# A change to a kernel

A Trainium2 kernel in raw Bass. Each change is traced through the code before it is run; then its result is given, and at the end why.

## The inputs

From the reference program:

~~~python
kernel_name = 'mk_adaln_attn_ffn_d1_seqx_r4_2db937'
~~~

The reference program's inputs, by name, type and shape:

~~~text
x: float32 [32, 64, 1024]
cond_128: float32 [32, 128]
fside_S_0: float32 [64]
L0_cond_W0: float32 [128, 128]
L0_cond_b0: float32 [128]
L0_cond_W1: float32 [128, 128]
L0_cond_b1: float32 [128]
L0_cond_W2: float32 [128, 8]
L0_cond_b2: float32 [8]
L0_cond_weight: float32 [8, 64, 64, 1]
L0_cond_bias_k: float32 [8, 64]
L0_attn_w_attn: float32 [3072, 1024]
L0_attn_w_proj: float32 [1024, 1024]
L0_attn_adapter_wte: float32 [10, 1024]
L0_attn_gating: float32 [1]
L0_cond2_weight: float32 [64, 16, 9]
L0_cond2_c_weight: float32 [64, 128]
L0_ffn_W_base: float32 [1024, 1024]
L0_ffn_b_base: float32 [1024]
L0_ffn_W_router: float32 [8, 1024]
L0_ffn_A: float32 [8, 16, 1024]
L0_ffn_B: float32 [8, 1024, 16]
~~~

## The kernel

This version passes the check below. Parts that the changes do not touch are left out, as marked.

~~~python
from contextlib import ExitStack
import numpy as np
import concourse.bass as bass
from concourse import mybir
F32 = mybir.dt.float32
F32R = mybir.dt.float32r
U32 = mybir.dt.uint32
ALU = mybir.AluOpType
ACT = mybir.ActivationFunctionType
AX = mybir.AxisListType.X
ds = bass.ds
P = 128
NB, NC, L = 32, 64, 1024
TOK = NB * NC
HD = 32
GH = P // HD
NG = L // P
UT = 512
NU = TOK // UT
UB = UT // NC
UP = UB // 2
KC = L // P
NP = NB // 2
NA = 10
# ... lines 25 to 28 left out
KW = 2 * NC + 2 * NA
PH = 8
CONV = NC // CG
NF = L + NE * RANK + NE
# ... lines 33 to 36 left out
Q_, K_, V_ = 0, 1, 2
# ... lines 38 to 40 left out
def wait(eng, sem, value):
    if not isinstance(value, int) or value > 0:
        eng.wait_ge(sem, value)
def split_passes(hi_l, lo_l, hi_r, lo_r):
    return ((hi_l, hi_r), (hi_l, lo_r), (lo_l, hi_r))
class Space:
    def __init__(self, nc, prefix, at):
        self.nc, self.prefix, self.at = nc, prefix, at
# ... lines 49 to 55 left out
def mixing(nc, ctx, d, psum, z, z_f, z_raw, ctx_dram, aggb_dram, first_weights, places):
    wst, whi, wlo, whi_f, w_first, w_hi, w_lo = first_weights
    tiny_at, small_at, aggT_at, x_at, aggb_at = places
    bank = [psum[:, 512 * i:512 * (i + 1)] for i in range(8)]
    small_bank, turned_bank, agg_psum = bank[7], bank[3], bank[5:7]
    def sem(name):
        return ctx.enter_context(nc.semaphore(name))
    sb = Space(nc, "m", tiny_at).take
    mlp = sb("mlp", [P, sum(MLP_COLS)])
    condT, w0, b0, w1, b1, w2, cwT = split_columns(mlp, MLP_COLS)
# ... lines 66 to 72 stand in the diff
    attT = sb("attT", [NM, NB])
    biask = sb("biask", [NM, NC])
    aggb_rows = sb("aggb_rows", [NB, NC])
    sb = Space(nc, "m", small_at).take
    mix = sb("mix", [P, sum(MIX_COLS)])
    mixw, pick = split_columns(mix, MIX_COLS)
    h0 = sb("h0", [P, NB])
# ... lines 80 to 85 stand in the diff
    aggb = [Space(nc, "m", at).take(f"aggb{u}", [P, UT]) for u, at in enumerate(aggb_at)]
    mlp_in = sem("m_mlp_in")
    consts = sem("m_consts")
    ones_set = sem("m_ones_set")
    ctx_mm = sem("m_ctx_mm")
    ctx_set = sem("m_ctx_set")
    ctx_out = sem("m_ctx_out")
    cleared = sem("m_cleared")
# ... lines 94 to 97 left out
    att_turned = sem("m_att_turned")
    att_spread = sem("m_att_spread")
    attT_copied = sem("m_attT_copied")
# ... lines 101 to 106 stand in the diff
    x_in = [sem(f"m_x_in{j}") for j in range(NX)]
    z_mm = sem("m_z_mm")
    z_sum = sem("m_z_sum")
    z_hi = sem("m_z_hi")
    z_lo = sem("m_z_lo")
    NCONST = 5
    HALVES = ((0, UP), (UP, NP))
    def slot_bank(i, half):
        return bank[(0, 1, 2, 4)[2 * (i % 2) + half]]
# ... lines 116 to 122 left out
    class Sync:
        def load_x(sp, i):
            if i >= NX:
                sp.wait_ge(z_mm, i - NX + 1)
            sp.dma_start(xbuf[i % NX][:], d["x"][2 * i:2 * i + 2].rearrange("b c l -> (b c) l")).then_inc(x_in[i % NX], 16)
        def load_w(sp, x):
            sp.dma_start(wst[:, :, x, :], d["wqkvT"][0][:, :, x, :]).then_inc(w_first[x], 16)
        def begin(sp):
# ... lines 131 to 134 left out
            sp.dma_start(ident[:], d["ident"][0:NB, 0:NB]).then_inc(consts, 16)
            sp.dma_start(biask[:], d["biask"]).then_inc(consts, 16)
            Sync.load_x(sp, 0)
            Sync.load_w(sp, K_)
            Sync.load_x(sp, 1)
            sp.wait_ge(ctx_set, 1)
# ... lines 141 to 153 stand in the diff
            pe.matmul(small_bank[:, 0:NB], w0, condT, start=True, stop=True).then_inc(mlp_mm, 1)
            pe.matmul(turned_bank[0:NB, 2 * NB:2 * NB + NC], condT, cwT, start=True, stop=True).then_inc(ctx_mm, 1)
            pe.wait_ge(mlp_act, 1)
            pe.matmul(small_bank[:, 64:64 + NB], w1, h0[:], start=True, stop=True).then_inc(mlp_mm, 1)
# ... lines 158 to 160 left out
            pe.matmul(small_bank[0:NB, 128:128 + NM], h1[:], w2, start=True, stop=False)
            pe.matmul(small_bank[0:NB, 128:128 + NM], ones[0:1, 0:NB], b2[:], start=False, stop=True).then_inc(mlp_mm, 1)
            pe.wait_ge(soft, 5)
            pe.matmul(turned_bank[:, 0:NB], att_wide[:].rearrange("b o k -> b (o k)"), ident[:], start=True, stop=True
                      ).then_inc(att_turned, 1)
            pe.wait_ge(attT_copied, 1)
            pe.matmul(small_bank[0:NB, 256:256 + NC], attT[:], biask[:], start=True, stop=True).then_inc(aggb_mm, 1)
            pe.wait_ge(att_spread, 1)
            for n in range(OB):
                for b in range(2):
                    mm = pe.matmul(agg_psum[n // 2][NC * b:NC * (b + 1), 256 * (n % 2):256 * (n % 2 + 1)],
                                   mixw[:, n * NC:(n + 1) * NC], att_sel[:, b, :, :].rearrange("p o i -> p (o i)"),
# ... lines 173 to 178 stand in the diff
            pe.wait_ge(x_in[i % NX], 16 * (i // NX + 1))
            wait(pe, z_sum, i - 1)
            for c in range(KC):
                mm = pe.matmul(slot_bank(i, c // 4)[:, (c % 4) * P:(c % 4 + 1) * P], xbuf[i % NX][:, c * P:(c + 1) * P],
                               aggT[:, i, :, :].rearrange("p b o -> p (b o)"), start=True, stop=True)
            mm.then_inc(z_mm, 1)
    class Scalar:
        def begin(act):
            for n, (h, b) in enumerate(((h0, b0), (h1, b1))):
                act.wait_ge(mlp_mm, n + 1)
                act.activation(h[:], small_bank[:, 64 * n:64 * n + NB], ACT.Gelu, bias=b[:, 0:1]).then_inc(mlp_act, 1)
            act.wait_ge(soft, 2)
            act.activation(att[:], att[:], ACT.Exp).then_inc(soft_exp, 1)
            act.wait_ge(att_turned, 1)
            act.activation(attT[:], turned_bank[0:NM, 0:NB], ACT.Copy).then_inc(attT_copied, 1)
            act.wait_ge(aggb_mm, 1)
            act.activation(aggb_rows[:], small_bank[0:NB, 256:256 + NC], ACT.Copy).then_inc(aggb_copied, 1)
            Scalar.weight_hi(act, K_)
            act.wait_ge(agg_mm, 1)
            act.wait_ge(cleared, 1)
# ... lines 199 to 204 stand in the diff
        def high(act, i):
            act.wait_ge(z_sum, i + 1)
            act.activation(z_place(z, i, 0), raw_place(i), ACT.Copy).then_inc(z_hi, 1)
    class Vector:
        def begin(dve):
            dve.memset(ones[:], 1.0).then_inc(ones_set, 1)
            dve.wait_ge(consts, 16 * NCONST)
            dve.wait_ge(ctx_mm, 1)
            dve.tensor_tensor(ctx_bias[:], turned_bank[0:NB, 2 * NB:2 * NB + NC], fside[:], ALU.add).then_inc(ctx_set, 1)
            dve.wait_ge(mlp_mm, 3)
            dve.reduce_max(stat[:, 0:1], small_bank[0:NB, 128:128 + NM], AX).then_inc(soft, 1)
            dve.wait_ge(soft, 1)
            dve.tensor_scalar(att[:], small_bank[0:NB, 128:128 + NM], stat[:, 0:1], None, ALU.subtract).then_inc(soft, 1)
# ... lines 218 to 222 left out
            dve.tensor_scalar(att_wide[:], att[:].rearrange("b (a k) -> b a k", a=1).broadcast_to([NB, P // NM, NM]),
                              stat[:, 2:3], None, ALU.mult).then_inc(soft, 1)
            dve.wait_ge(att_turned, 1)
            dve.wait_ge(attT_copied, 1)
            dve.tensor_tensor(
                att_sel[:],
# ... lines 229 to 234 stand in the diff
            for i0, i1 in HALVES:
                for b in range(2):
                    agg_copy(dve.tensor_copy, 1, b, i0, i1).then_inc(agg_copied[1], 1)
        def weight_lo(dve, x):
            dve.wait_ge(w_hi[x], 1)
            dve.tensor_tensor(wlo[:, :, x, :], wst[:, :, x, :], whi_f[:, :, x, :], ALU.subtract).then_inc(w_lo[x], 1)
        def add(dve, i):
            dve.wait_ge(z_mm, i + 1)
            dve.wait_ge(aggb_in[i // UP], 16)
            bias = aggb[i // UP][:, i % UP * P:(i % UP + 1) * P].rearrange("p (a t) -> p a t", a=1)
            if i % 2 == 0:
                dve.tensor_tensor(raw_place(i), psum[:, 0:1024].rearrange("p (c t) -> p c t", t=P),
                                  bias.broadcast_to([P, KC, P]), ALU.add).then_inc(z_sum, 1)
            else:
                for half in range(2):
                    add = dve.tensor_tensor(raw_place(i)[:, 4 * half:4 * half + 4, :],
                                            slot_bank(i, half).rearrange("p (c t) -> p c t", t=P),
                                            bias.broadcast_to([P, 4, P]), ALU.add)
                add.then_inc(z_sum, 1)
        def low(dve, i):
            dve.wait_ge(z_hi, i + 1)
            dve.tensor_tensor(z_place(z, i, 1), raw_place(i), z_place(z_f, i, 0), ALU.subtract).then_inc(z_lo, 1)
    def clear(pool):
        pool.memset(aggT[:], 0.0).then_inc(cleared, 1)
    return (Sync, clear, Tensor, Scalar, Vector), ctx_out, z_mm, z_sum, z_lo
def program(nc, d, psum, z, zbase, y_dram, x1_dram, ctx_dram, aggb_dram, weights, out):
    wst, whi, wlo, whi_f, w_first, w_in, w_hi, w_lo = weights
    bank = [psum[:, 512 * i:512 * (i + 1)] for i in range(8)]
    with ExitStack() as ctx:
        def sem(name):
            return ctx.enter_context(nc.semaphore(name))
# ... lines 266 to 274 left out
        wfhi = [front.take(f"wfhi{i}", [P, NF], F32R) for i in range(KC - 1)]
        front.at = zbase + NU * Z
        wf_raw = [front.take(f"wf_raw{i}", [P, NF]) for i in range(KC)]
        wflo = [alias(f"wflo{i}", raw, [P, NF]) for i, raw in enumerate(wf_raw)]
        wfhi.append(front.take(f"wfhi{KC - 1}", [P, NF], F32R))
        yst = over.take("yst", [P, KC, P])
        yhi = over.take("yhi", [P, KC, P], F32R)
        ylo = over.take("ylo", [P, KC, P], F32R)
        xt = over.take("xt", [P, L])
        x1 = over.take("x1", [P, L])
        x1b = over.take("x1b", [P, L])
        osb = over.take("osb", [P, L])
# ... lines 287 to 292 stand in the diff
        wte2 = adapters.take("wte2", [P, KC * 2 * NA + P - 2 * NA], F32R)
        wte2_parts = wte2[:, 0:KC * 2 * NA].rearrange("p (c b a) -> p c b a", b=2, a=NA)
        adapters.at = max(adapters.at, front.at)
        both = Space(nc, "", adapters.at)
        ident = both.take("ident", [P, P])
        bbase = both.take("bbase", [P, L])
        toep = both.take("toep", [P, CONV, 2, P])
        iota = both.take("iota", [P, NE])
        x8 = both.take("x8", [P, 2 * CONV, L // PH + 1])
        attn = Space(nc, "a", both.at)
        sb = attn.take
        kbd = sb("kbd", [P, UB, KW])
        kbd_pad = sb("kbd_pad", [P, UB * (2 * 2 * NC - KW)])
        qr = sb("qr", [P, UT])
# ... lines 307 to 314 left out
        vbd = sb("vbd", [P, UP, 2, 2, 2 * HD])
        prob = [sb(f"prob{t}", [P, 8, NC]) for t in range(2)]
        pT = [sb(f"pT{t}", [P, UP, P]) for t in range(2)]
# ... lines 318 to 331 left out
        NCTX = 2
        ctxb = [sb(f"ctxb{i}", [P, P]) for i in range(NCTX)]
        pairs = Space(nc, "f", both.at)
# ... lines 335 to 340 stand in the diff
        hwTlo = sb("hwTlo", [P, P], F32R)
        lg = sb("lg", [P, NE])
        top = sb("top", [P, 8])
# ... lines 344 to 346 left out
        loraB = sb("loraB", [P, L])
        loraBhi = sb("loraBhi", [P, L], F32R)
        loraBlo = sb("loraBlo", [P, L], F32R)
        assert attn.at <= nc.sbuf_usable_end and pairs.at <= nc.sbuf_usable_end
        bS, bY, bQ, bK, bV = bank[0:4], bank[4], bank[5], bank[6], bank[7]
        bAT, bPT, bAD = bS[0], bS[1:3], bS[3]
        SW = 2 * P
# ... lines 354 to 356 left out
        bF, bC, bP, bT = psum[:, 0:3 * 512], psum[:, 3 * 512:5 * 512], psum[:, 5 * 512:7 * 512], psum[:, 7 * 512:8 * 512]
        CW = 388
        cuts = [(512 * i, CW * i, min(CW * (i + 1), NF)) for i in range(3)]
        HID = 512 * 2 + L - 2 * CW
        consts = sem("a_consts")
        cleared = sem("a_cleared")
        wte_hi = sem("a_wte_hi")
        wte_lo = sem("a_wte_lo")
        mm_done = {Q_: sem("a_q_mm"), K_: sem("a_k_mm"), V_: sem("a_v_mm")}
        turned = {Q_: sem("a_q_turned"), K_: sem("a_k_turned")}
        rotated = {Q_: sem("a_q_rotated"), K_: sem("a_k_rotated")}
# ... lines 368 to 371 left out
        vbd_set = sem("a_vbd_set")
# ... lines 373 to 383 left out
        ashifted = sem("a_ashifted")
# ... lines 385 to 401 left out
        y_copied = sem("a_y_copied")
        y_out = sem("a_y_out")
        NCONST, NCLEAR, NFCONST = 10, 4, 3
# ... lines 405 to 412 left out
        ctxb_in = [sem(f"f_ctxb_in{i}") for i in range(NCTX)]
        y_in = sem("f_y_in")
        y_hi = sem("f_y_hi")
# ... lines 416 to 421 stand in the diff
        loraB_in = sem("f_loraB_in")
        x8_in = sem("f_x8_in")
        conv_mm = sem("f_conv_mm")
        conv_set = sem("f_conv_set")
        c_hi = sem("f_c_hi")
        c_lo = sem("f_c_lo")
        ffn_mm = sem("f_ffn_mm")
# ... lines 429 to 434 left out
        lora_lo = sem("f_lora_lo")
        hwT_hi = sem("f_hwT_hi")
        hwT_set = sem("f_hwT_set")
# ... lines 438 to 443 stand in the diff
            return t.manual_sbuf_range[0]
        parts, ctx_out, z_mm, z_sum, z_lo = mixing(
# ... lines 446 to 452 stand in the diff
        def first(g, u):
            return isinstance(g, int) and g == 0 and u == 0
        def last(g):
            return isinstance(g, int) and g == NG - 1
        def refill(g, u):
            return u == NU - 1 and not last(g)
# ... lines 459 to 472 stand in the diff
                sp.dma_start(dst[:], d[src]).then_inc(fconsts, 16)
            def store_y(g, u):
                sp.wait_ge(y_copied, NU * g + u + 1)
# ... lines 476 to 479 left out
            def load_ctx(p):
                if p >= NCTX:
                    sp.wait_ge(conv_set, 2 * (p - NCTX + 1))
                sp.dma_start(ctxb[p % NCTX][:], ctx_dram[:, ds(p * P, P)].broadcast_to([P, P])).then_inc(ctxb_in[p % NCTX], 16)
# ... lines 484 to 486 left out
            def load_x(p):
                wait(sp, x1_set, p)
                sp.dma_start(xt[:], d["x"][ds(p * 2, 2)].rearrange("b c l -> (b c) l")).then_inc(x_in, 16)
            def early(u):
                if u == 1:
                    sp.wait_ge(mm_done[V_], NU * (NG - 1) + 1)
                    for c in range(KC):
                        sp.dma_start(wp_raw[:, c, :], d["wprojT"][c]).then_inc(wp_in, 16)
                if u == NU - 1:
                    sp.wait_ge(mm_done[V_], NU * NG - 1)
                    sp.wait_ge(y_out, 16 * (NU * (NG - 1) + 1))
# ... lines 498 to 515 left out
            def put_aside(p):
                sp.wait_ge(x1_set, p + 1)
                sp.dma_start(x1_dram[ds(p, 1)].rearrange("a t l -> (a t) l"), x1[:]).then_inc(x1_out, 16)
            def spread(p):
                sp.wait_ge(x1_out, 16 * (p + 1))
                wait(sp, conv_mm, 2 * p)
                for f in range(PH):
                    q, u = (f - TAPS // 2) % PH, int(f < TAPS // 2)
# ... lines 524 to 529 stand in the diff
            for n in range(NG * NU):
                unit_step(n // NU, n % NU)
            for i in range(2, KC - 1):
                sp.wait_ge(mm_done[V_], NU * NG)
# ... lines 534 to 536 left out
            load_x(1)
            spread(0)
            sp.wait_ge(proj_mm, 2)
            load_wf(KC - 1)
            store_y(NG - 1, NU - 1)
# ... lines 542 to 544 left out
            def pair_step(p, ahead):
                if ahead >= 2:
# ... lines 547 to 553 stand in the diff
                    put_aside(p + 2)
                    spread(p + 2)
# ... lines 556 to 570 stand in the diff
                pool.tensor_tensor(x1b[:].rearrange("p (m q) -> p q m", q=PH), x1[:].rearrange("p (q m) -> p q m", q=PH),
                                   bbase[:].rearrange("p (m q) -> p q m", q=PH), ALU.add).then_inc(x1b_set, 1)
            def pair_step(p, ahead):
                if ahead >= 1:
                    add_bias(p + 1)
            pool.wait_ge(aprobs, 2 * NG * NU)
            add_bias(0)
            for p in range(NP):
                pair_step(p, min(3, NP - 1 - p))
        @block.tensor
        def _(pe):
            mix_tensor.begin(pe)
            def attend_scores(m, groups):
                pe.wait_ge(rotated[Q_], m + 1)
# ... lines 585 to 587 left out
                wait(pe, ashifted, m)
                pe.wait_ge(akbd_set, groups)
                pe.wait_ge(avs_set, groups)
                for s in range(UP):
                    for b in range(2):
                        for t in range(2):
                            heads = slice(2 * HD * t, 2 * HD * (t + 1))
                            at = (s % 2) * SW
                            mm = pe.matmul(bS[2 * t + s // 2][NC * b:NC * b + NC, at:at + KW],
                                           qr[heads, (2 * s + b) * NC:(2 * s + b + 1) * NC],
                                           kbd[heads, 2 * s + b, :], start=True, stop=True)
                            if s == UP - 1 and b == 1:
                                mm.then_inc(scores, 1)
# ... lines 601 to 613 left out
            def attend_values(m, groups):
                y = y_bank(m)
                pe.wait_ge(aT_copied, m + 1)
                pe.wait_ge(avbd_set, groups)
                wait(pe, y_copied, m)
                pe.matmul(y[:], avbd[:], aT[:], start=True, stop=True)
                pe.wait_ge(vbd_set, m + 1)
                pe.wait_ge(pT_copied, 2 * m + 2)
                for s in range(UP):
                    for b in range(2):
                        for hp in range(2):
                            mm = pe.matmul(y[2 * HD * hp:2 * HD * (hp + 1), (2 * s + b) * NC:(2 * s + b + 1) * NC],
                                           vbd[:, s, b, hp, :], pT[hp][:, s, NC * b:NC * b + NC],
                                           start=False, stop=True, skip_group_check=True)
                mm.then_inc(y_mm, 1)
# ... lines 629 to 632 left out
            def project_chunk(x, dst, g, u, c):
# ... lines 634 to 637 left out
                for i, (w, zs) in enumerate(split_passes(whi, wlo, z[:, u, 0, c, :], z[:, u, 1, c, :])):
                    mm = pe.matmul(dst, w[:, c, x, :], zs,
# ... lines 640 to 650 left out
            def project_adapter(g, n):
                pe.wait_ge(wte_lo, 1)
                pe.wait_ge(w_lo[V_], g + 1)
                wait(pe, ashifted, n)
                for c in range(KC):
                    for i, w in enumerate((whi, wlo)):
                        mm = pe.matmul(bAD[:, 0:2 * P], wte2[:, c * 2 * NA:c * 2 * NA + P],
                                       w[:, c, K_:V_ + 1, :].rearrange("p x c -> p (x c)"),
                                       start=(c == 0 and i == 0), stop=(c == KC - 1 and i == 1))
                mm.then_inc(akv_mm, 1)
            def unit_step(g, u):
# ... lines 662 to 671 left out
                wait(pe, turned[Q_], n)
                project_qkv(Q_, bQ, g, u)
# ... lines 674 to 677 left out
                wait(pe, vbd_set, n)
                project_qkv(V_, bV, g, u)
                if att:
                    attend_values(n - 1, groups)
# ... lines 682 to 694 stand in the diff
            def convolve(p):
                pe.wait_ge(x8_in, 16 * PH * (p + 1))
                wait(pe, conv_set, 2 * p)
                for b in range(2):
                    for g in range(CONV):
                        for j in range(2):
                            o = 512 * b + P * g
                            mm = pe.matmul(bC[:, o:o + P], x8[:, CONV * b + g, j:j + P], toep[:, g, j, :],
                                           start=(j == 0), stop=(j == 1))
                    mm.then_inc(conv_mm, 1)
            def last_layer(p, columns, c):
                if isinstance(p, int) and p == 0:
# ... lines 707 to 713 stand in the diff
                        at, n0, n1 = cuts[k]
                        mm = pe.matmul(bF[:, at:at + n1 - n0], a[:, c, :], w[c][:, n0:n1],
                                       start=(c == 0 and i == 0), stop=(c == KC - 1 and i == 2))
                        if c == KC - 1 and i == 2 and k == 2:
                            mm.then_inc(hidden_mm, 1)
                        if c == KC - 1 and i == 2 and k == 1:
                            mm.then_inc(ffn_mm, 1)
            def turn_hidden(p):
# ... lines 722 to 738 stand in the diff
                for i in range(AHEAD):
                    mix_tensor.mix(pe, i)
                pe.wait_ge(z_lo, UP)
                i = AHEAD
                for x, dst in ((K_, bK), (Q_, bQ), (V_, bV)):
                    for c in range(KC):
                        project_chunk(x, dst, 0, 0, c)
                        if c % 2 and i < NP:
                            mix_tensor.mix(pe, i)
                            i += 1
                    if x == Q_:
                        project_adapter(0, 0)
            first_step()
            for n in range(1, NG * NU):
                unit_step(n // NU, n % NU)
            m = NG * NU - 1
            pe.wait_ge(turned[Q_], NG * NU)
            pe.wait_ge(turned[K_], NG * NU)
# ... lines 757 to 792 stand in the diff
        def _(act):
            mix_scalar.begin(act)
            for i in range(UP):
# ... lines 796 to 802 stand in the diff
            mix_scalar.weight_hi(act, V_)
            for i in range(UP + 3, NP - 5):
                mix_scalar.high(act, i)
            def split_hi(x, g, n):
                act.wait_ge(w_in, 16 * g)
                wait(act, mm_done[x], n)
                if x != Q_:
                    wait(act, akv_mm, g)
                act.activation(whi[:, :, x, :], wst[:, :, x, :], ACT.Copy).then_inc(w_hi[x], 1)
            def attend_exp(m):
                for t in range(2):
                    act.wait_ge(shifted, 2 * m + t + 1)
                    act.activation(prob[t][:], prob[t][:], ACT.Exp, scale=SCALE).then_inc(exped, 1)
                act.wait_ge(ashifted, m + 1)
                act.activation(atmp[:], atmp[:], ACT.Exp, scale=ASCALE).then_inc(aexped, 1)
            def attend_copies(m):
                act.wait_ge(a_tr, m + 1)
                wait(act, y_mm, m)
                act.activation(aT[:], bAT[:], ACT.Copy).then_inc(aT_copied, 1)
                for t, src in enumerate(bPT):
                    act.wait_ge(p_tr, 2 * m + t + 1)
                    act.activation(pT[t][:].rearrange("p s q -> p (s q)"), src[:], ACT.Copy).then_inc(pT_copied, 1)
            def y_copy(m):
                act.wait_ge(y_mm, m + 1)
                wait(act, y_out, 16 * m)
                act.activation(ysb[:], y_bank(m)[:], ACT.Copy).then_inc(y_copied, 1)
            def wproj_hi(c0, c1):
                for c in range(c0, c1):
                    act.wait_ge(mm_done[V_], NU * (NG - 1) + 2)
                    act.wait_ge(wp_in, 16 * KC)
                    act.activation(wphi[:, c, :], wp_raw[:, c, :], ACT.Copy).then_inc(wp_hi, 1)
            def wffn_hi(i0, i1):
                for i in range(i0, i1):
                    act.wait_ge(mm_done[V_], NU * NG)
                    act.wait_ge(wf_in[i], 16)
                    act.activation(wfhi[i][:], wf_raw[i][:], ACT.Copy).then_inc(wf_hi_set, 1)
            def split_y(p):
                act.wait_ge(y_in, 16 * (p + 1))
                wait(act, proj_mm, y_free(p))
                if p == 1:
# ... lines 843 to 852 stand in the diff
                act.activation(rs[:, 1:2], rs[:, 0:1], ACT.Exp).then_inc(route_exp, 1)
                act.wait_ge(hw_tr, p + 1)
                wait(act, lora_mm, 2 * p)
                act.activation(hwThi[:], bT[:, 0:P], ACT.Copy).then_inc(hwT_hi, 1)
            def unit_step(g, u):
# ... lines 858 to 868 left out
                for h in range(GH):
                    cp = act.activation(kbd[HD * h:HD * (h + 1), :, h % 2 * NC:(h % 2 + 1) * NC],
                                        kr[HD * h:HD * (h + 1), :].rearrange("p (b k) -> p b k", k=NC), ACT.Copy)
# ... lines 872 to 874 left out
                if n == 0:
                    for i in range(NP - 5, NP - 2):
                        mix_scalar.high(act, i)
                if u == 0:
                    act.wait_ge(akv_mm, g + 1)
# ... lines 880 to 887 stand in the diff
                    split_hi(Q_, g + 1, n + 1)
                if u == 0:
                    act.wait_ge(ak_tr, g + 1)
                    wait(act, scores, 2 * n)
                    for h in range(GH):
                        at = 2 * NC + h % 2 * NA
                        cp = act.activation(kbd[HD * h:HD * (h + 1), :, at:at + NA],
# ... lines 895 to 900 stand in the diff
                if refill(g, u):
                    split_hi(V_, g + 1, n + 1)
                if att:
# ... lines 904 to 909 stand in the diff
                            vbd[NC * h:NC * (h + 1), :, b, :, HD * h:HD * (h + 1)],
                            bV[NC * b:NC * (b + 1), :].rearrange("p (s a h e) -> p s a h e", s=UP, a=2, h=2)[:, :, :, h, :],
                            ACT.Copy)
                cp.then_inc(vbd_set, 1)
            for n in range(NG * NU):
                unit_step(n // NU, n % NU)
            m = NG * NU - 1
# ... lines 917 to 926 left out
            act.activation(loraBhi[:], loraB[:], ACT.Copy).then_inc(lora_hi, 1)
# ... lines 928 to 936 left out
        def _(dve):
# ... lines 938 to 973 left out
            def attend_softmax(m):
# ... lines 975 to 1007 left out
                dve.tensor_scalar(astat[:, 2, :], astat[:, 2, :], gate[:, 0:1], None, ALU.mult).then_inc(agated, 1)
                dve.wait_ge(agated, m + 1)
                wait(dve, a_tr, m)
                dve.tensor_tensor(atmp[:], atmp[:], aspread(2), ALU.mult).then_inc(aweighted, 1)
# ... lines 1012 to 1016 left out
                dve.tensor_tensor(parts[:, 1], flat, parts[:, 0].bitcast(F32), ALU.subtract).then_inc(aprobs, 1)
# ... lines 1018 to 1023 left out
            def wffn_lo(i):
                dve.wait_ge(wf_hi_set, i + 1)
                dve.tensor_tensor(wflo[i][:], wf_raw[i][:], wfhi[i][:].bitcast(F32), ALU.subtract).then_inc(wf_lo, 1)
            def split_y(p):
                dve.wait_ge(y_hi, p + 1)
                wait(dve, proj_mm, y_free(p))
                if p == 1:
                    dve.wait_ge(mm_done[V_], NU * NG)
                dve.tensor_tensor(y_hi_lo[p][1][:], yst[:], y_hi_lo[p][0][:].bitcast(F32), ALU.subtract).then_inc(y_lo, 1)
            def residual(p):
                dve.wait_ge(proj_mm, p + 1)
# ... lines 1035 to 1045 stand in the diff
                    dve.wait_ge(conv_mm, 2 * p + b + 1)
                    dve.tensor_tensor(
                        ct[:, :, tokens].rearrange("p q (g o) -> p g q o", g=CONV),
                        bC[:, 512 * b:512 * (b + 1)].rearrange("p (g q o) -> p g q o", g=CONV, q=PH),
# ... lines 1050 to 1057 stand in the diff
                def then(ins):
                    ins.then_inc(route, 1)
                    count[0] += 1
                    dve.wait_ge(route, base + count[0])
                dve.wait_ge(hidden_mm, p + 1)
                dve.tensor_copy(lg[:], bF[:, HID + P:HID + P + NE]).then_inc(route, 1)
                count[0] += 1
                then(dve.max(top[:], bF[:, HID + P:HID + P + NE]))
                dve.tensor_tensor(rs[:, 0:1], top[:, 1:2], top[:, 0:1], ALU.subtract).then_inc(route, 1)
# ... lines 1067 to 1081 left out
                dve.tensor_tensor(hw[:].rearrange("p (e r) -> p e r", r=RANK),
                                  bF[:, HID:HID + P].rearrange("p (e r) -> p e r", r=RANK),
                                  we[:, 2, :].rearrange("p (e a) -> p e a", a=1).broadcast_to([P, NE, RANK]),
                                  ALU.mult).then_inc(hw_set, 1)
                dve.wait_ge(hwT_hi, p + 1)
                wait(dve, lora_mm, 2 * p)
                dve.tensor_tensor(hwTlo[:], bT[:, 0:P], hwThi[:].bitcast(F32), ALU.subtract).then_inc(hwT_set, 1)
            def finish(p):
                dve.wait_ge(lora_mm, 2 * p + 1)
                dve.wait_ge(x1b_set, p + 1)
                wait(dve, stored, 16 * p)
                dve.tensor_tensor(osb[:, 2 * CW:L], bF[:, 1024:HID], x1b[:, 2 * CW:L], ALU.add).then_inc(hidden_free, 1)
                dve.wait_ge(lora_mm, 2 * p + 2)
# ... lines 1095 to 1100 stand in the diff
                    mix_on(UP + 1, UP + 2)
                    mix_vector.weight_lo(dve, Q_)
                    mix_on(UP + 2, UP + 4)
# ... lines 1104 to 1110 stand in the diff
                if n == 0:
                    mix_on(NP - 5, NP - 1)
# ... lines 1113 to 1120 stand in the diff
                    split_lo(K_, g + 1, n + 1)
                    split_lo(Q_, g + 1, n + 1)
                    split_lo(V_, g + 1, n + 1)
                if u == 0:
                    dve.wait_ge(akbd_set, g + 1)
                    wait(dve, avbd_set, g)
                    dve.tensor_tensor(avs[:], bAD[:, AVS:AVS + P], amask[:], ALU.mult).then_inc(avs_set, 1)
                    dve.wait_ge(avs_set, g + 1)
                    dve.tensor_scalar(avh[:], avs[:], alow[:, 0:1], None, ALU.mult).then_inc(avh_set, 1)
                    dve.wait_ge(avh_set, g + 1)
                    wait(dve, y_mm, n)
                    dve.tensor_tensor(avbd[:], avs[:], avh[:].bitcast(F32), ALU.subtract).then_inc(avbd_set, 1)
# ... lines 1133 to 1137 left out
            for n in range(NG * NU):
                unit_step(n // NU, n % NU)
            split_y(1)
            for i in range(3):
                wffn_lo(i)
            residual(0)
# ... lines 1144 to 1152 stand in the diff
            dve.tensor_tensor(loraBlo[:], loraB[:], loraBhi[:].bitcast(F32), ALU.subtract).then_inc(lora_lo, 1)
            def pair_step(p, ahead):
# ... lines 1155 to 1166 stand in the diff
                pair_step(p, min(3, NP - 1 - p))
ROUTE_EXP, ROUTE_ALL = 3, 12
def build(nc, d, out):
    y_dram = nc.dram_tensor("y_scratch", (NP, P, NG, P), F32).ap()
    ctx_dram = nc.dram_tensor("ctx_scratch", (1, TOK), F32).ap()
    aggb_dram = nc.dram_tensor("aggb_scratch", (1, TOK), F32).ap()
    x1_dram = nc.dram_tensor("x1_scratch", (NP, P, L), F32).ap()
    with ExitStack() as ctx:
        psum = ctx.enter_context(nc.psum_tensor("psum", [P, 8 * 512], F32))
# ... lines 1176 to 1181 left out
        w_first = {x: ctx.enter_context(nc.semaphore(f"w_first{x}")) for x in (Q_, K_, V_)}
        w_his = {x: ctx.enter_context(nc.semaphore(f"w_hi_set{x}")) for x in (Q_, K_, V_)}
        w_los = {x: ctx.enter_context(nc.semaphore(f"w_lo_set{x}")) for x in (Q_, K_, V_)}
# ... lines 1185 to 1247 left out
~~~

## The check

Each version is built for the chip and then run in the instruction-level simulator with its race detector on. The run must end, and the outputs must be finite and agree with the reference within bounds. A version can fail by a data race, a semaphore race, a deadlock, NaN or inf, wrong values, a read of memory that it has not written, or a refusal by the build. The simulator fills memory that was never written with NaN and refuses most reads of bytes that still belong to an earlier tile.

## Change 1, to the kernel above

~~~diff
--- before.py
+++ after.py
@@ -66,7 +66,7 @@
     fside = sb("fside", [NB, NC])
     ctx_bias = sb("ctx_bias", [NB, NC])
     b2 = sb("b2", [1, NM])
-    ones = sb("ones", [1, NB])
+    ones = sb("ones", [UB, P])
     ident = sb("ident", [NB, NB])
     att = sb("att", [NB, NM])
     stat = sb("stat", [NB, 4])
@@ -80,6 +80,7 @@
     h1 = sb("h1", [P, NB])
     att_wide = sb("att_wide", [NB, P // NM, NM])
     att_sel = sb("att_sel", [P, 2, P // NM, NP])
+    aggb_diag = sb("aggb_diag", [UB, UB, NC])
     aggT = Space(nc, "m", aggT_at).take("aggT", [P, NP, 2, NC])
     NX = len(x_at)
     xbuf = [Space(nc, "m", at).take(f"x{j}", [P, L]) for j, at in enumerate(x_at)]
@@ -101,6 +102,8 @@
     aggb_mm = sem("m_aggb_mm")
     aggb_copied = sem("m_aggb_copied")
     aggb_out = sem("m_aggb_out")
+    aggb_spread = sem("m_aggb_spread")
+    aggb_wide = sem("m_aggb_wide")
     aggb_in = [sem(f"m_aggb_in{u}") for u in range(NU)]
     agg_mm = sem("m_agg_mm")
     agg_copied = [sem(f"m_agg_copied{q}") for q in range(2)]
@@ -141,13 +144,12 @@
             sp.dma_start(ctx_dram.rearrange("a (b o) -> (a b) o", o=NC), ctx_bias[:]).then_inc(ctx_out, 16)
             sp.wait_ge(aggb_copied, 1)
             sp.dma_start(aggb_dram.rearrange("a (b o) -> (a b) o", o=NC), aggb_rows[:]).then_inc(aggb_out, 16)
-            Sync.load_x(sp, 2)
+            for i in range(2, NX):
+                Sync.load_x(sp, i)
             sp.wait_ge(aggb_out, 16)
-            for u in range(NU):
+            for u in range(1, NU):
                 sp.dma_start(aggb[u][:], aggb_dram[:, u * UT:(u + 1) * UT].broadcast_to([P, UT])).then_inc(aggb_in[u], 16)
-                if u == 0:
-                    Sync.load_w(sp, Q_)
-            Sync.load_w(sp, V_)
+            Sync.load_w(sp, Q_)
     class Tensor:
         def begin(pe):
             pe.wait_ge(mlp_in, 16)
@@ -173,6 +175,10 @@
                                    start=True, stop=True)
                 if n % 2:
                     mm.then_inc(agg_mm, 1)
+            pe.wait_ge(aggb_spread, 1)
+            pe.wait_ge(ctx_set, 1)
+            pe.matmul(turned_bank[:], ones[:], aggb_diag[:].rearrange("p b o -> p (b o)"), start=True, stop=True
+                      ).then_inc(aggb_wide, 1)
         def mix(pe, i):
             for q in range(2):
                 pe.wait_ge(agg_copied[q], 2 if i < UP else 4)
@@ -199,6 +205,9 @@
             for i0, i1 in HALVES:
                 for b in range(2):
                     agg_copy(lambda o, i: act.activation(o, i, ACT.Copy), 0, b, i0, i1).then_inc(agg_copied[0], 1)
+                if i0 == 0:
+                    act.wait_ge(aggb_wide, 1)
+                    act.activation(aggb[0][:], turned_bank[:], ACT.Copy).then_inc(aggb_in[0], 16)
         def weight_hi(act, x):
             act.wait_ge(w_first[x], 16)
             act.activation(whi[:, :, x, :], wst[:, :, x, :], ACT.Copy).then_inc(w_hi[x], 1)
@@ -229,6 +238,11 @@
                 turned_bank[:, 0:NB].rearrange("p (i b a) -> p b a i", b=2, a=1).broadcast_to([P, 2, P // NM, NP]),
                 pick.rearrange("p (b o a) -> p b o a", b=1, a=1).broadcast_to([P, 2, P // NM, NP]), ALU.mult
                 ).then_inc(att_spread, 1)
+            dve.wait_ge(aggb_mm, 1)
+            dve.tensor_tensor(aggb_diag[:],
+                              small_bank[0:UB, 256:256 + NC].rearrange("p (a o) -> p a o", a=1).broadcast_to([UB, UB, NC]),
+                              ident[0:UB, 0:UB].rearrange("p (b a) -> p b a", a=1).broadcast_to([UB, UB, NC]), ALU.mult
+                              ).then_inc(aggb_spread, 1)
             Vector.weight_lo(dve, K_)
             dve.wait_ge(agg_mm, 2)
             dve.wait_ge(cleared, 1)
@@ -287,6 +301,7 @@
         ct = over.take("ct", [P, KC, P])
         assert over.at == zbase + 3 * Z
         y_hi_lo = [(yhi, ylo)] * NP
+        c_hi_lo = [None] * (NP - 1) + [(yhi, ylo)]
         y_hi_lo[1] = tuple(alias(f"y{part}_next", w[KC - 1], [P, KC, P]) for part, w in (("hi", wfhi), ("lo", wf_raw)))
         adapters_at = zbase + NU * Z + 3 * KC * 3 * P * 4
         adapters = Space(nc, "a", adapters_at)
@@ -335,6 +350,7 @@
         sb = pairs.take
         chi = sb("chi", [P, KC, P], F32R)
         clo = sb("clo", [P, KC, P], F32R)
+        c_hi_lo[0:NP - 1] = [(chi, clo)] * (NP - 1)
         assert pairs.at == both.at + UB * GH * NC * 4
         hw = sb("hw", [P, P])
         hwThi = sb("hwThi", [P, P], F32R)
@@ -416,6 +432,7 @@
         y_lo = sem("f_y_lo")
         x_in = sem("f_x_in")
         proj_mm = sem("f_proj_mm")
+        x1_half = sem("f_x1_half")
         x1_set = sem("f_x1_set")
         x1b_set = sem("f_x1b_set")
         x1_out = sem("f_x1_out")
@@ -438,6 +455,7 @@
         lora_mm = sem("f_lora_mm")
         hidden_free = sem("f_hidden_free")
         out_set = sem("f_out_set")
+        part_set = sem("f_part_set")
         stored = sem("f_stored")
         bank_free = (out_set, out_set, hidden_free)
         def place(t):
@@ -446,7 +464,7 @@
             nc, ctx, d, psum, z, z[:, :, :, :, :].bitcast(F32),
             [Space(nc, "f", zbase + u * Z + Z // 2).take(f"z_raw{u}", [P, KC, UT]) for u in range(NU)], ctx_dram, aggb_dram,
             (wst, whi, wlo, whi_f, w_first, w_hi, w_lo),
-            (place(kbd_pad), place(qr), place(bbase), [place(t) for t in (x8, prob[0], pT[0])],
+            (place(kbd_pad), place(qr), place(bbase), [place(t) for t in (x8, prob[0], pT[0], vbd)],
              [place(t) for t in (vT, aprob, aT, ysb)]))
         mix_sync, mix_clear, mix_tensor, mix_scalar, mix_vector = parts
         block = ctx.enter_context(nc.Block())
@@ -459,14 +477,18 @@
         def y_free(p):
             return {1: 0, 2: 1}.get(p, p)
         def y_bank(m):
-            return bY if m < NG * NU - 1 else bV
+            return bY if m < NG * NU - 1 else bK
+        def proj_banks(p):
+            return (bV, bQ) if p == 1 else (bQ, bK)
         @block.sync
         def _(sp):
             mix_sync.begin(sp)
+            mix_sync.load_x(sp, 4)
             for dst, src in ((wte, "wteT"), (cosT, "cos"), (sinT, "sin"), (mask, "mask"), (ident, "ident"),
                              (gate, "gate"), (asel, "asel"), (amask, "amask"), (afold, "afold"), (alow, "alow")):
                 sp.dma_start(dst[:], d[src]).then_inc(consts, 16)
-            for i in range(3, NP):
+            mix_sync.load_w(sp, V_)
+            for i in range(5, NP):
                 mix_sync.load_x(sp, i)
             sp.wait_ge(z_mm, NP)
             for dst, src in ((iota, "iota"), (bbase, "bbase"), (toep, "toep")):
@@ -524,6 +546,11 @@
                     sp.dma_start(x8[CG * f:CG * (f + 1), :, u:u + L // PH],
                                  x1_dram[ds(p, 1)].rearrange("a (g c) (q m) -> (a c) g q m", c=CG, q=PH)[:, :, q, :]
                                  ).then_inc(x8_in, 16)
+            def store_last():
+                for i, k in enumerate((2, 0, 1)):
+                    n0, n1 = cuts[k][1], min(cuts[k][2], L)
+                    sp.wait_ge(part_set, i + 1)
+                    sp.dma_start(out[NB - 2:NB].rearrange("b c l -> (b c) l")[:, n0:n1], osb[:, n0:n1]).then_inc(stored, 16)
             def store_out(p):
                 sp.wait_ge(out_set, p + 1)
                 sp.dma_start(out[ds(p * 2, 2)].rearrange("b c l -> (b c) l"), osb[:]).then_inc(stored, 16)
@@ -547,7 +574,10 @@
                     load_x(p + 2)
                 if ahead >= 3:
                     load_y(p + 3)
-                store_out(p)
+                if ahead >= 1:
+                    store_out(p)
+                else:
+                    store_last()
                 if p + NCTX < NP:
                     load_ctx(p + NCTX)
                 if ahead >= 2:
@@ -556,15 +586,16 @@
             for p in range(NP):
                 pair_step(p, min(3, NP - 1 - p))
             sp.wait_ge(y_out, 16 * NG * NU)
-            sp.wait_ge(stored, 16 * NP)
+            sp.wait_ge(stored, 16 * (NP + 2))
         @block.gpsimd
         def _(pool):
             mix_clear(pool)
             pool.memset(wte2[:].bitcast(F32), 0.0).then_inc(cleared, 1)
-            for t in (kbd, vbd):
-                pool.memset(t[:], 0.0).then_inc(cleared, 1)
+            pool.memset(kbd[:], 0.0).then_inc(cleared, 1)
             pool.wait_ge(z_sum, 2 * UP)
             pool.memset(aprob[:].bitcast(F32), 0.0).then_inc(cleared, 1)
+            pool.wait_ge(z_mm, NP)
+            pool.memset(vbd[:], 0.0).then_inc(cleared, 1)
             def add_bias(p):
                 pool.wait_ge(x1_set, p + 1)
                 wait(pool, out_set, p)
@@ -682,13 +713,16 @@
             def project_out(p, c0, c1):
                 if c0 == 0:
                     pe.wait_ge(y_lo, p + 1)
-                    wait(pe, x1_set, p)
+                    if p == 1:
+                        pe.wait_ge(x1_half, 1)
+                    else:
+                        wait(pe, x1_set, p)
                 for c in range(c0, c1):
                     if p == 0:
                         pe.wait_ge(wp_lo, c + 1)
                     for i, (y, w) in enumerate(split_passes(*y_hi_lo[p], wphi, wplo)):
                         for n in range(2):
-                            mm = pe.matmul(bP[:, n * 512:(n + 1) * 512], y[:, c, :], w[:, c, n * 512:(n + 1) * 512],
+                            mm = pe.matmul(proj_banks(p)[n], y[:, c, :], w[:, c, n * 512:(n + 1) * 512],
                                            start=(c == 0 and i == 0), stop=(c == KC - 1 and i == 2))
                 if c1 == KC:
                     mm.then_inc(proj_mm, 1)
@@ -707,7 +741,7 @@
                     pe.wait_ge(wf_lo, c + 1)
                 if c == 0:
                     pe.wait_ge(c_lo, 2 * (p + 1))
-                for i, (a, w) in enumerate(split_passes(chi, clo, wfhi, wflo)):
+                for i, (a, w) in enumerate(split_passes(*c_hi_lo[p], wfhi, wflo)):
                     for k in columns:
                         if c == 0 and i == 0:
                             wait(pe, bank_free[k], p)
@@ -722,17 +756,17 @@
                 pe.wait_ge(hw_set, p + 1)
                 wait(pe, hwT_set, p)
                 pe.transpose(bT[:, 0:P], hw[:], ident[:]).then_inc(hw_tr, 1)
-            def low_rank(p):
-                if isinstance(p, int) and p == 0:
+            def low_rank(p, columns=(2, 0, 1)):
+                if p == 0:
                     pe.wait_ge(lora_lo, 1)
                 pe.wait_ge(hwT_set, p + 1)
-                for k in (2, 0, 1):
+                for k in columns:
                     at, n0, n1 = cuts[k]
                     n1 = min(n1, L)
                     for h, w in split_passes(hwThi, hwTlo, loraBhi, loraBlo):
                         mm = pe.matmul(bF[:, at:at + n1 - n0], h[:], w[:, n0:n1],
                                        start=False, stop=True, skip_group_check=True)
-                    if k != 0:
+                    if k != 0 or p == NP - 1:
                         mm.then_inc(lora_mm, 1)
             def first_step():
                 AHEAD = UP + 2
@@ -757,36 +791,39 @@
             turn_values(m)
             project_out(0, 0, KC)
             attend_scores(m, NG)
-            project_out(1, 0, 6)
+            pe.wait_ge(vbd_set, NG * NU)
+            project_out(1, 0, KC)
             attend_transposes(m)
-            project_out(1, 6, KC)
-            attend_values(m, NG)
+            pe.wait_ge(ashifted, NG * NU)
+            pe.wait_ge(y_copied, NG * NU - 1)
             pe.wait_ge(fconsts, 16 * NFCONST)
             pe.wait_ge(edges, 2)
             convolve(0)
+            pe.wait_ge(x1_set, 1)
+            attend_values(m, NG)
+            pe.wait_ge(y_copied, NG * NU)
             project_out(2, 0, 2)
             def pair_step(p, ahead):
                 if ahead >= 2:
                     for c in range(KC):
                         last_layer(p, (2, 0, 1), c)
-                    c0, c1, c2 = (2, 5, 6) if p == 0 else (0, 3, 5)
+                    c0, c1 = (2, 5) if p == 0 else (0, 3)
                     project_out(p + 2, c0, c1)
-                    if p == 0:
-                        pe.wait_ge(y_copied, NG * NU)
                     turn_hidden(p)
-                    project_out(p + 2, c1, c2)
+                    convolve(p + 1)
                     low_rank(p)
-                    convolve(p + 1)
-                    project_out(p + 2, c2, KC)
+                    project_out(p + 2, c1, KC)
                     return
                 for k in (2, 0, 1):
                     if k == 1:
                         turn_hidden(p)
                     for c in range(KC):
                         last_layer(p, (k,), c)
-                if ahead == 1:
-                    convolve(p + 1)
-                low_rank(p)
+                        if ahead == 1 and k == 1 and c == 4:
+                            convolve(p + 1)
+                        if ahead == 0 and k == 1 and c == 3:
+                            low_rank(p, (2, 0))
+                low_rank(p, (1,) if ahead == 0 else (2, 0, 1))
             for p in range(NP):
                 pair_step(p, min(3, NP - 1 - p))
         @block.scalar
@@ -796,7 +833,7 @@
                 mix_scalar.high(act, i)
             mix_scalar.weight_hi(act, Q_)
             act.wait_ge(consts, 16 * NCONST)
-            act.wait_ge(cleared, NCLEAR - 1)
+            act.wait_ge(cleared, 2)
             act.activation(wte2_parts[:, :, 0, :], wte[:], ACT.Copy).then_inc(wte_hi, 1)
             for i in range(UP, UP + 3):
                 mix_scalar.high(act, i)
@@ -843,10 +880,13 @@
                     act.wait_ge(mm_done[V_], NU * NG)
                 act.activation(y_hi_lo[p][0][:], yst[:], ACT.Copy).then_inc(y_hi, 1)
             def split_conv(p):
-                wait(act, ffn_mm, p)
+                if p < NP - 1:
+                    wait(act, ffn_mm, p)
+                else:
+                    act.wait_ge(proj_mm, NP)
                 for b in range(2):
                     act.wait_ge(conv_set, 2 * p + b + 1)
-                    act.activation(chi[:, :, NC * b:NC * (b + 1)], ct[:, :, NC * b:NC * (b + 1)], ACT.Copy
+                    act.activation(c_hi_lo[p][0][:, :, NC * b:NC * (b + 1)], ct[:, :, NC * b:NC * (b + 1)], ACT.Copy
                                    ).then_inc(c_hi, 1)
             def route_and_copy(p):
                 act.wait_ge(route, ROUTE_EXP + ROUTE_ALL * p)
@@ -880,8 +920,7 @@
                     wait(act, ak_tr, g)
                     act.activation(akv[:], bAD[0:2 * NA, 0:2 * P], ACT.Copy).then_inc(akv_copied, 1)
                 if n == 0:
-                    for i in range(NP - 2, NP):
-                        mix_scalar.high(act, i)
+                    mix_scalar.high(act, NP - 2)
                 if att:
                     attend_copies(n - 1)
                 if refill(g, u):
@@ -895,6 +934,8 @@
                                             bAD[HD * h:HD * (h + 1), AKT:AKT + NA].rearrange("p (b a) -> p b a", b=1)
                                             .broadcast_to([HD, UB, NA]), ACT.Copy)
                     cp.then_inc(akbd_set, 1)
+                if n == 0:
+                    mix_scalar.high(act, NP - 1)
                 act.wait_ge(mm_done[V_], n + 1)
                 wait(act, v_tr, n)
                 act.activation(vT[:], bV[:], ACT.Copy).then_inc(vT_copied, 1)
@@ -904,6 +945,8 @@
                     y_copy(n - 1)
                 act.wait_ge(v_tr, n + 1)
                 wait(act, y_mm, n)
+                if n == 0:
+                    act.wait_ge(cleared, NCLEAR)
                 for b in range(2):
                     for h in range(2):
                         cp = act.activation(
@@ -1035,11 +1078,24 @@
                 dve.wait_ge(x_in, 16 * (p + 1))
                 wait(dve, x1b_set, p)
                 wait(dve, x1_out, 16 * p)
-                dve.tensor_tensor(x1[:].rearrange("p (q m) -> p m q", q=PH), bP.rearrange("p (m q) -> p m q", q=PH),
-                                  xt[:].rearrange("p (m q) -> p m q", q=PH), ALU.add).then_inc(x1_set, 1)
+                if p >= 2:
+                    dve.tensor_tensor(x1[:].rearrange("p (q m) -> p m q", q=PH), bP.rearrange("p (m q) -> p m q", q=PH),
+                                      xt[:].rearrange("p (m q) -> p m q", q=PH), ALU.add).then_inc(x1_set, 1)
+                    return
+                for n, src in enumerate(proj_banks(p)):
+                    half = slice(P // 2 * n, P // 2 * (n + 1))
+                    add = dve.tensor_tensor(x1[:].rearrange("p (q m) -> p m q", q=PH)[:, half, :],
+                                            src.rearrange("p (m q) -> p m q", q=PH),
+                                            xt[:].rearrange("p (m q) -> p m q", q=PH)[:, half, :], ALU.add)
+                    if p == 0 and n == 0:
+                        add.then_inc(x1_half, 1)
+                add.then_inc(x1_set, 1)
             def convolved(p):
                 wait(dve, c_lo, 2 * p)
-                wait(dve, ffn_mm, p)
+                if p < NP - 1:
+                    wait(dve, ffn_mm, p)
+                else:
+                    dve.wait_ge(proj_mm, NP)
                 dve.wait_ge(ctxb_in[p % NCTX], 16 * (p // NCTX + 1))
                 for b in range(2):
                     tokens = slice(NC * b, NC * (b + 1))
@@ -1050,8 +1106,8 @@
                         ctxb[p % NCTX][:, b * NC:(b + 1) * NC].rearrange("p (g a o) -> p g a o", g=CONV, a=1)
                         .broadcast_to([P, CONV, PH, CG]), ALU.add).then_inc(conv_set, 1)
                     dve.wait_ge(c_hi, 2 * p + b + 1)
-                    dve.tensor_tensor(clo[:, :, tokens], ct[:, :, tokens], chi[:, :, tokens].bitcast(F32), ALU.subtract
-                                      ).then_inc(c_lo, 1)
+                    dve.tensor_tensor(c_hi_lo[p][1][:, :, tokens], ct[:, :, tokens],
+                                      c_hi_lo[p][0][:, :, tokens].bitcast(F32), ALU.subtract).then_inc(c_lo, 1)
             def router(p):
                 base = ROUTE_ALL * p
                 count = [0]
@@ -1095,6 +1151,14 @@
                 dve.tensor_tensor(osb[:, 0:2 * CW].rearrange("p (a c) -> p a c", a=2),
                                   bF[:, 0:1024].rearrange("p (a c) -> p a c", a=2)[:, :, 0:CW],
                                   x1b[:, 0:2 * CW].rearrange("p (a c) -> p a c", a=2), ALU.add).then_inc(out_set, 1)
+            def finish_last():
+                dve.wait_ge(x1b_set, NP)
+                wait(dve, stored, 16 * (NP - 1))
+                for i, k in enumerate((2, 0, 1)):
+                    at, n0, n1 = cuts[k]
+                    n1 = min(n1, L)
+                    dve.wait_ge(lora_mm, 2 * (NP - 1) + i + 1)
+                    dve.tensor_tensor(osb[:, n0:n1], bF[:, at:at + n1 - n0], x1b[:, n0:n1], ALU.add).then_inc(part_set, 1)
             def unit_step(g, u):
                 n = NU * g + u
                 if n == 0:
@@ -1104,7 +1168,7 @@
                     mix_vector.weight_lo(dve, V_)
                     mix_on(UP + 4, NP - 5)
                 if n == 1:
-                    dve.wait_ge(cleared, NCLEAR)
+                    dve.wait_ge(cleared, NCLEAR - 1)
                 if not first(g, u):
                     attend_softmax(n - 1)
                 rotate(K_, bK, kr, n, ((kbd_set, n),), n)
@@ -1113,8 +1177,8 @@
                 rotate(Q_, bQ, qr, n, ((scores, 2 * n),), n)
                 if n == 0:
                     mix_on(NP - 1, NP)
+                if n == 1:
                     mix_vector.low(dve, NP - 1)
-                if n == 1:
                     dve.memset(x8[0:P // 2, :, 0:1], 0.0).then_inc(edges, 1)
                     dve.memset(x8[P // 2:P, :, L // PH:L // PH + 1], 0.0).then_inc(edges, 1)
                 if refill(g, u):
@@ -1144,9 +1208,10 @@
             attend_softmax(NG * NU - 1)
             split_y(2)
             residual(1)
+            wffn_lo(3)
             dve.wait_ge(fconsts, 16 * NFCONST)
             convolved(0)
-            for i in range(3, KC):
+            for i in range(4, KC):
                 wffn_lo(i)
             dve.wait_ge(y_out, 16 * NG * NU)
             dve.wait_ge(lora_hi, 1)
@@ -1155,12 +1220,11 @@
                 if ahead >= 2 and p > 0:
                     split_y(p + 2)
                 router(p)
-                if ahead >= 2:
-                    finish(p)
                 if ahead >= 1:
                     convolved(p + 1)
-                if ahead < 2:
                     finish(p)
+                else:
+                    finish_last()
                 if ahead >= 2:
                     residual(p + 2)
             for p in range(NP):
~~~

### Trace

1. The hunks, in order.
- `ones` grows to [UB, P] = [8, 128]; new `aggb_diag` [8, 8, 64]; new semaphores `aggb_spread`, `aggb_wide`.
- Sync: x loads up to NX are issued in `begin`, the aggb loads start at u = 1, and the Q weight follows.
- Tensor: a new matmul writes all of `turned_bank` (bank 3).
- Scalar: a copy of bank 3 into `aggb[0]`, adding 16 to `aggb_in[0]`.
- Vector: a new product reads `small_bank` (bank 7) and writes `aggb_diag`.
- `c_hi_lo` puts the last pair's conv split in yhi/ylo.
- `x1_half` and `part_set` are added; xbuf gains the `vbd` place (NX becomes 4).
- `y_bank` of the last unit becomes bK; `proj_banks` is added.
- Sync: load 4 comes before the constants, V's weight after them; `store_last`; the final stored count becomes NP + 2.
- Pool: the `vbd` memset goes last, after `z_mm`.
- Tensor tail: reordered projections, `convolve` and `low_rank`.
- Scalar: changed `cleared` counts, moved `high` calls, `split_conv`.
- Vector: `residual` by halves, `convolved`, `finish_last`, moved `low`, `wffn_lo(3)`.

2. `ones` and `aggb_diag`. The memset `dve.memset(ones[:], 1.0)` covers all 8 x 128, and `ones[0:1, 0:NB]` still reads ones. The product gives diag[b', b, o] = agg[b', o] * ident[b', b]; the contraction over 8 rows gives agg[b, o] on all 128 partitions. Columns 0..511 are blocks 0..7, which is u = 0. The output is 512 fp32, one bank, so values and shape hold.

3. Is bank 3 free when the wide matmul writes it? Its readers are `ctx_bias` (`pe.wait_ge(ctx_set, 1)`), the attT copy (PE waits `attT_copied` earlier) and `att_sel` (PE waits `att_spread`). All are waited for. Scalar's read waits `aggb_wide`, so this place closes.

4. Bank 7 around the new Vector read. The producer is `pe.matmul(small_bank[0:NB, 256:256 + NC], attT[:], biask[:], ...).then_inc(aggb_mm, 1)`. Two consumers now exist.
- Scalar: `act.wait_ge(aggb_mm, 1)`, then `act.activation(aggb_rows[:], small_bank[0:NB, 256:256 + NC], ACT.Copy)`, incrementing `aggb_copied`.
- Vector: `dve.wait_ge(aggb_mm, 1)`, then a `tensor_tensor` reading `small_bank[0:UB, 256:256 + NC]`.
Both touch bank 7, partitions 0 to 7 in common, the same quadrant 0.

5. Does anything else order these two reads? Vector's nearest earlier waits are `att_turned` and `attT_copied`, both before `aggb_mm` rises. Scalar's wait before its copy is `aggb_mm` alone. Vector does not wait on `aggb_copied`, and Scalar first needs something from this Vector read only at `aggb_wide`, after its copy. At `aggb_mm` = 1 both engines may start together: Scalar is idle in that wait, and Vector has only `att_sel` between `attT_copied` and its own wait.

6. Are two reads of one bank harmless? The Trainium skill's page on PSUM says that any two different engines on the same bank and 32-partition quadrant at once collide, reads against reads included, and that ScalarE-read with VectorE-read raised the error on every execute measured. The kernel's own habit agrees. For bank 3 Vector waits `att_turned` and then also `attT_copied`, although `attT_copied` only marks Scalar's read as done. For `bAD`, Vector waits `akbd_set`, which Scalar raises after its own reads of that bank. For `bT`, `hwTlo` waits `hwT_hi`. The new read lacks such a wait. It is an unordered access pair in one PSUM bank.

7. `aggb_in[0]`: Scalar adds 16 once, no DMA adds to it, and Vector waits for 16. One producer, so no other increment can meet the wait. `aggb[0]` lies at vT's place, and vT is first written after Scalar's waits for `z_sum` in `high`; Vector raises `z_sum` with the adds that read `aggb[0]`, behind its wait for `aggb_in[0]`.

8. xbuf 3 at `vbd`: UP*2*2*64 = 1024 floats, equal to L, so it fits. The Pool memset of `vbd` waits `z_mm` >= NP, after PE's last x read. Scalar's first write to `vbd` waits `cleared` >= NCLEAR = 4. The increments are wte2, kbd, aprob, vbd = 4; Scalar's wait of 2 covers wte2 and kbd, and Vector's wait of 3 covers aprob. The counts hold.

9. Sync order: load 4 waits `z_mm` >= 1. PE's `mix(0)` needs x 0, `agg_copied` and `aggT`, none behind that load. V's weight and the constants then flow. `z_sum` for i < 4 needs `aggb_in[0]`, from Scalar after the wide matmul, whose inputs precede it. No cycle appears.

10. Tail banks: `project_out(1)` writes bV (bank 7) and bQ (5); PE waits `vbd_set` for NG*NU, raised after Scalar's last bV read. `residual(0)` reads bQ first and raises `x1_half`, which `project_out(1)` awaits before overwriting bQ. `attend_values(m)` writes bK (6) after `x1_set` >= 1. `convolve(0)` writes banks 3 and 4 after `ashifted` and `y_copied` for NG*NU - 1. `project_out(2)` waits `x1_set` >= 2 and follows `y_copied` for NG*NU, so bK is free.

11. Last pair: `low_rank` raises `lora_mm` three times, in the order 2, 0, 1, matching `finish_last`'s 2*15 + 1, + 2, + 3. `part_set` rises to 3 and `store_last` makes three stores; 15 + 3 = NP + 2 = 18. yhi/ylo are reused only after `proj_mm` >= NP. The column-2 and column-0 reads touch banks 2 and 0 while PE finishes bank 1. These close.

12. Ranking: the only open fault is the pair of reads in step 5. It arises near the start, both sides released by the same increment. The forecast is a PSUM bank conflict between Scalar's `aggb_rows` copy and Vector's `aggb_diag` product, reported as a race. What doubt remains is whether the detector counts two reads; the kernel's extra waits for read pairs speak for it.

Verdict before the run: it fails with a data race (chance of passing: 14 in 100).

### Result

The version failed with a data race.

~~~text
PsumBankConflict: PSUM bank conflict (core 0): Activation READ(psum) and the earlier DVE READ(psum) both use PSUM bank 7, partitions 0-31, and nothing orders them: the earlier instruction is DVE instruction #9 and engine Activation is only synchronized with DVE instructions through #7.
Prior Instruction I-9731 : DVE TensorTensor wait:S[m_aggb_mm]>=1 out=[dt.float32@m_aggb_diag_157_set:[[512, 8], [1, 512]]] in=[dt.float32@psum_set+3840:[[4096, 8], [0, 8], [1, 64]], dt.float32@m_ident_146_set:[[32, 8], [1, 8], [0, 64]]] op=AluOpType.mult  update:S[m_aggb_spread]++1
Current Instruction I-8271 : ACT Activation wait:S[m_aggb_mm]>=1 out=[dt.float32@m_aggb_rows_151_set:[[64, 32], [1, 64]]] in=[dt.float32@psum_set+3840:[[4096, 32], [1, 64]], 0, 1, 0] func=ActivationFunctionType.Copy  update:S[m_aggb_copied]++1
~~~

## Trying a fix

Steps 4 to 6 found this fault: Activation's `aggb_rows` copy and DVE instruction #9, the `aggb_diag` product, both read bank 7, partitions 0-31, each behind `m_aggb_mm` >= 1 only. A repair must make Vector wait for `aggb_copied`, which Scalar already raises after its read.

~~~diff
--- before.py
+++ after.py
@@ -240,4 +240,5 @@
                 ).then_inc(att_spread, 1)
             dve.wait_ge(aggb_mm, 1)
+            dve.wait_ge(aggb_copied, 1)
             dve.tensor_tensor(aggb_diag[:],
                               small_bank[0:UB, 256:256 + NC].rearrange("p (a o) -> p a o", a=1).broadcast_to([UB, UB, NC]),
~~~

Scalar's copy completes before `aggb_copied` rises, so Vector's read of bank 7 follows it. No cycle arises: that copy needs only `aggb_mm`, which PE raises before it waits for `aggb_spread`. The semaphore rises once, so no count shifts. The remaining risk is a second fault in the reordered tail or the moved z steps, which this early conflict may have hidden; the printed waits there appear to close. Chance of passing: 83 in 100.

The patched version passed the check.

The pass confirms that ordering the two bank 7 reads removes the conflict and that no second fault stops the check; the patched version was not run on a chip. The patch cures the fault by making Vector's product follow Scalar's copy, and gives up only that overlap. The other order is open too: Scalar could wait for `aggb_spread` before its copy, so the "must" in the text before the patch is too strict. That text also gives partitions 0-31 for both reads; the product reads only partitions 0 to 7, and 0-31 is the quadrant that the message names. The hunks of the tail passed together and were not tested singly.

## Why change 1 failed

The Trainium skill's PSUM page gives the deciding rule: two engines reading one bank and quadrant at once collide, with an error and mostly wrong data. If the reads overlapped on a chip, that would be expected.

Before the change Scalar was, in the printed lines, the only reader of the result that `aggb_mm` marks; the change adds Vector's product as a second one, and nothing orders the two reads. Vector's earlier printed bank 7 reads come before `att_wide`, whose `soft` count PE awaits ahead of `att_turned`.

The trace in hindsight. Step 5 decided it, by finding that nothing orders the two reads with each other; step 6 then matched it to the read-against-read rule. One example in step 6 is no evidence of a habit: `hwTlo` subtracts `hwThi`, so its wait on `hwT_hi` is needed for the data in any case. The recounts in steps 8 and 11 hold: `vbd` has 4*2*2*64 = 1024 floats, `cleared` reaches 4, and the stores number 15 + 3 = 18. Step 12's open doubt, whether the detector counts two reads, is settled by the message, which names both as READ(psum). Step 9's finding of no cycle and the closed steps 10 and 11 agree with the pass of the patched version. Step 5's "Scalar is idle in that wait" is likely but not needed: the ordering argument holds whichever read comes first.

To carry over. When a change makes a second engine read a PSUM bank and quadrant that another engine also reads, at the same or other columns, check that some chain of waits puts one read after the other's completion; sharing the producer's semaphore orders each with the producer but not the two reads with each other.
